# A change to a kernel

A Trainium2 kernel in raw Bass. Each change is traced through the code before it is run; then its result is given, and at the end why.

## The inputs

From the reference program:

~~~python
kernel_name = 'mk_seq_preln_d1_jaxref_r4_0067f9'
~~~

The reference program's inputs, by name, type and shape:

~~~text
L0_attn_x: float32 [2, 2048, 256]
L0_attn_in_proj_w: float32 [1024, 256]
L0_attn_conv_w: float32 [512, 1, 4]
L0_attn_conv_b: float32 [512]
L0_attn_x_proj_w: float32 [33, 512]
L0_attn_A_log: float32 [16]
L0_attn_D: float32 [512]
L0_attn_out_proj_w: float32 [256, 512]
L0_ffn_W_exp: float32 [256, 1024]
L0_ffn_b_exp: float32 [1024]
L0_ffn_up_weights: float32 [10, 512, 2, 2]
L0_ffn_up_bias: float32 [1024]
L0_ffn_down_weights: float32 [10, 512, 2, 2]
L0_ffn_W_con: float32 [1024, 256]
L0_ffn_b_con: float32 [256]
L0_ffn_down_bias: float32 [256]
~~~

## The kernel

This version passes the check below. Parts that the changes do not touch are left out, as marked.

~~~python
from contextlib import ExitStack
import concourse.bass as bass
from concourse import mybir
F32 = mybir.dt.float32
F32R = mybir.dt.float32r
PARTS = ("high", "low")
PASSES = ((0, 0), (0, 1), (1, 0))
ALU = mybir.AluOpType
ACT = mybir.ActivationFunctionType
AXIS_X = mybir.AxisListType.X
P = 128
BATCH = 2
LENGTH = 2048
DM = 256
DI = 512
NS = 16
TAPS = 4
HID = 1024
TILE = 512
TILES = LENGTH // TILE
GR = TILE // P
MB = DM // P
CB = DI // P
HB = HID // P
BL = 16
NB = P // BL
HALO = TAPS - 1
XD = 1 + 2 * NS
SLOT = 32
LOW = 7
HIGH = 3
# ... lines 32 to 49 stand in the diff
RING = 3
HRING = 2
FIRST_HALF_STEPS, VECTOR_STEPS = 50, 58
class Signal:
    def __init__(self, handle, count):
        self.handle, self.count, self.total = handle, count, BATCH * count
    def value(self, k, b, n, ago=0):
        return k * self.total + (b - ago) * self.count + n
class Banks:
    def __init__(self, nc, ctx, name, tiles, order):
# ... lines 60 to 62 left out
        self.place, self.products, self.takes = {}, [0] * len(tiles), [0] * len(tiles)
        for n, use in enumerate(order):
            bank = n % len(tiles)
            before = self.takes[bank]
            self.products[bank] += 1
            self.takes[bank] += TAKES.get(use[0], 1)
            self.place[use] = (bank, self.products[bank], before, self.takes[bank])
    def bank(self, use):
        return self.place[use][0]
    def value(self, k, use, ago, of):
        name, i, b = use
        place = self.place[(name, i, (b - ago) % BATCH)]
        total = (self.products if of == "written" else self.takes)[place[0]]
        n = place[{"written": 1, "free": 2, "read": 3}[of]]
        return place[0], (k + (b - ago) // BATCH) * total + n
# ... lines 78 to 80 left out
):
    ctx = ExitStack()
    with ctx:
        def sb(name, shape, dt=F32):
            return ctx.enter_context(nc.sbuf_tensor(name, shape, dt))
        def sem(name):
            return ctx.enter_context(nc.semaphore(name))
        with ExitStack() as under:
            low_w, paths, (wexpT, mixed) = (
                [under.enter_context(nc.sbuf_tensor(f"{name}{i}", shape, F32)) for i in range(2)]
                for name, shape in (("low_w", [P, 2 * HID]), ("paths", [P, HID]), ("mixed", [P, HB, DM + 1])))
        w_up = [sb(f"w_up_{part}", [P, MB, HID], F32R) for part in PARTS]
        hid = [sb(f"hid_{part}", [P, HRING, TILE], F32R) for part in PARTS]
        w_down = [sb(f"w_down_{part}", [P, HB, DM + 1], F32R) for part in PARTS]
        w_in = [sb(f"w_in_{part}", [P, MB, 2 * DI], F32R) for part in PARTS]
        w_x = sb("w_x", [P, CB, XD])
        w_out = sb("w_out", [P, CB, DM])
        bias_up = sb("bias_up", [P, HB])
        bias_out = sb("bias_out", [P, DM])
        taps = sb("taps", [P, CB, TAPS])
        tap_bias = sb("tap_bias", [P, CB])
        skip = sb("skip", [P, CB])
        rates = sb("rates", [P, NS])
        ident = sb("ident", [P, P])
        after = sb("after", [P, P])
# ... lines 106 to 115 left out
        x_in = [sb(f"x_in{b}", [P, GR, DM]) for b in range(BATCH)]
        xn1 = [sb(f"xn1_{b}", [P, GR, DM]) for b in range(BATCH)]
        xnT = [sb(f"xnT_{part}", [P, MB, TILE], F32R) for part in PARTS]
        xi = sb("xi", [P, CB, HALO + TILE])
        halo = [sb(f"halo{b}", [P, CB, HALO]) for b in range(BATCH)]
        xc = [sb(f"xc{b}", [P, CB, TILE]) for b in range(BATCH)]
        z = [sb(f"z{b}", [P, CB, TILE]) for b in range(BATCH)]
        x_tok = sb("x_tok", [P, GR, DI])
        state = [sb(f"state{b}", [P, DI]) for b in range(BATCH)]
        state_end = [sb(f"state_end{b}", [NS, DI]) for b in range(BATCH)]
# ... lines 126 to 151 left out
        yg = sb("yg", [P, CB, TILE])
        x1 = sb("x1", [P, GR, DM])
        x1b_xn2 = sb("x1b_xn2", [P, 2, GR, DM])
# ... lines 155 to 159 left out
        var_eps = sb("var_eps", [P, 2 * BATCH, GR])
        rstd = sb("rstd", [P, 2 * BATCH, GR])
        wide = [ctx.enter_context(nc.psum_tensor(f"wide{i}", [P, TILE], F32)) for i in range(RING)]
        small = [ctx.enter_context(nc.psum_tensor(f"small{i}", [P, TILE], F32)) for i in range(RING)]
        acc = ctx.enter_context(nc.psum_tensor("acc", [P, GR, DM], F32))
# ... lines 165 to 183 left out
        x_loaded = [sem(f"x_loaded{b}") for b in range(BATCH)]
        out_stored = Signal(sem("out_stored"), 16)
        var1 = Signal(sem("var1"), 1)
        rstd1 = Signal(sem("rstd1"), 1)
        norm1 = Signal(sem("norm1"), 1)
        var2 = Signal(sem("var2"), 1)
        rstd2 = Signal(sem("rstd2"), 1)
        norm2 = Signal(sem("norm2"), 1)
        halo_moved = Signal(sem("halo_moved"), 1)
# ... lines 193 to 199 stand in the diff
        dB_ready = Signal(sem("dB_ready"), 1)
        delta_ready = Signal(sem("delta_ready"), 1)
        gap_w_ready = Signal(sem("gap_w_ready"), 1)
        c_placed = Signal(sem("c_placed"), 1)
        bd_ready = Signal(sem("bd_ready"), 1)
        sums_ready = Signal(sem("sums_ready"), 1)
        decays_ready = Signal(sem("decays_ready"), 1)
        group_decay_ready = Signal(sem("group_decay_ready"), 1)
        gaps_ready = Signal(sem("gaps_ready"), 1)
        diag_gaps = Signal(sem("diag_gaps"), 1)
        diag_exp = Signal(sem("diag_exp"), 1)
        diag_summed = Signal(sem("diag_summed"), 1)
        c_start_ready = Signal(sem("c_start_ready"), 1)
        cbd_ready = Signal(sem("cbd_ready"), 1)
        b_end_ready = Signal(sem("b_end_ready"), 1)
        first_state = Signal(sem("first_state"), 1)
        states_ready = Signal(sem("states_ready"), 1)
        gated = Signal(sem("gated"), CB)
        x1b_ready = Signal(sem("x1b_ready"), 1)
        hid_high = Signal(sem("hid_high"), HB)
        hid_ready = Signal(sem("hid_ready"), HB)
        down_steps = Signal(sem("down_steps"), HB - 1)
        vector_steps = Signal(sem("vector_steps"), VECTOR_STEPS // BATCH)
        by_vector = [var1, norm1, var2, norm2, convolved, abs_ready, dB_ready, delta_ready, gap_w_ready, sums_ready,
                     gaps_ready, diag_summed, c_start_ready, cbd_ready, b_end_ready, states_ready, gated, hid_ready]
        by_scalar = [halo_moved, xi_copied, xc_ready, z_ready, exp_ready, decays_ready, group_decay_ready, diag_exp,
# ... lines 226 to 249 left out
        W1 = DM + 1
        flat = "p a b -> p (a b)"
        raw_in = xc[0][:, :, :].rearrange(flat).rearrange("p (e d) -> p e d", d=DM)
        raw_exp = xc[1][:, :, :].rearrange(flat).rearrange("p (m h) -> p m h", h=HID)
        raw_out = sb("raw_out", [P, MB, DI])
# ... lines 255 to 258 left out
        raw_con = yg[:, :, :].rearrange(flat).rearrange("p (g d) -> p g d", d=DM)
        con_mixed = x1b_xn2[:, :, :, :].rearrange("p a b d -> p (a b) d")
        high_w = [sb(f"high_w{i}", [P, HIGH, HB // 2, 4]) for i in range(2)]
        bias_raw = sb("bias_raw", [P, 2, DM])
        up_bias_sb = sb("up_bias_sb", [P, HB])
# ... lines 264 to 267 left out
        steps = [
            [("w_in", m, 0) for m in range(MB)],
            [("w_in", m, 1) for m in range(MB)],
# ... lines 271 to 283 left out
            [("w_up", m, h) for m in range(MB) for h in range(2)],
            [("w_down", q, 0) for q in range(4)],
        ]
        products = [product for step in steps for product in step]
        number = {product: n for n, product in enumerate(products)}
# ... lines 289 to 298 left out
        def mixing(i, stage):
            span, transposed = 2**stage, i == DOWN
            for g in range(HB):
# ... lines 302 to 317 left out
        def _(sp):
# ... lines 319 to 331 left out
            sp.dma_start(wexpT[:, :, DM], b_exp.rearrange("(g p) -> p g", p=P), allow_slow_non_contiguous=True).then_inc(s_loaded, 16)
# ... lines 333 to 349 left out
            with sp.Fori(1, TILES) as k:
                for b in range(BATCH):
                    load(k, b)
                for b in range(BATCH):
                    store(k, b)
            for b in range(BATCH):
# ... lines 356 to 358 left out
        def _(pool):
# ... lines 360 to 403 left out
            for b in range(BATCH):
# ... lines 405 to 424 left out
            def place_c(k, b):
                read(pool, k, "xdtok", 0, b)
                written(pool, k, "cb", 1, b, ago=1)
# ... lines 428 to 431 left out
            def mask_b(k, b):
                pool.wait_ge(dB_ready.handle, dB_ready.value(k, b, 1))
                written(pool, k, "bd", 0, b, ago=1)
# ... lines 435 to 445 left out
            def residual_with_bias(k, b):
                read(pool, k, "out", 1, b)
                pool.wait_ge(out_stored.handle, out_stored.value(k, b, 16, ago=1))
                pool.tensor_tensor(x1b, x1[:, :, :], bias_out[:, :].unsqueeze(1).to_broadcast([P, GR, DM]),
                                   ALU.add).then_inc(x1b_ready.handle, 1)
            def first_half(k, first=False):
                for b in range(BATCH):
                    place_c(k, b)
                    mask_b(k, b)
                    if b == 0:
                        diagonal_gaps(k, 0)
                        if first:
                            multiply_paths(DOWN, range(1, LOW))
                rstd_of(k, 0, BATCH, var2, rstd2)
            def second_half(k, last=False):
                residual_with_bias(k, 0)
                diagonal_gaps(k, 1)
                rstd_of(k, 1, BATCH + 1, var2, rstd2)
                residual_with_bias(k, 1)
                if not last:
                    for b in range(BATCH):
                        rstd_of(k + 1, b, b, var1, rstd1)
            multiply_paths(UP, range(1, LOW))
            first_half(1, first=True)
            with pool.Fori(1, TILES) as k:
                second_half(k)
                first_half(k + 1)
            second_half(TILES, last=True)
        @block.tensor
        def _(pe):
            def make(product):
# ... lines 477 to 485 left out
                elif name == "w_x":
                    pe.wait_ge(w_loaded["x_proj"], 16)
                    for g in range(CB):
                        last = pe.transpose(bank[:, g * XD:(g + 1) * XD], raw_x[:, g * P:(g + 1) * P], ident[0:XD, 0:XD])
                elif name == "w_out":
                    pe.wait_ge(w_loaded["out_proj"], 16)
                    for q in range(2):
                        for o in range(MB):
                            at = (q * MB + o) * P
                            last = pe.transpose(bank[:, at:at + P], raw_out[:, o, (2 * i + q) * P:(2 * i + q + 1) * P], ident[:, :])
                elif name == "wexpT":
                    pe.wait_ge(w_loaded["exp"], 16)
                    for g in range(2):
                        for m in range(MB):
                            at = (g * MB + m) * P
# ... lines 501 to 525 left out
                elif name == "w_up":
# ... lines 527 to 529 left out
                else:
                    pe.wait_ge(paths_ready, 2)
                    pe.wait_ge(mixed_up[DOWN], HIGH)
                    for g in range(2):
                        last = pe.matmul(bank[:, g * DM:(g + 1) * DM], paths[DOWN][:, (2 * i + g) * P:(2 * i + g + 1) * P],
                                         con_mixed[:, 2 * i + g, :], start=True, stop=True)
                last.then_inc(made, 1)
            def prepare(step):
                for product in steps[step]:
                    make(product)
                if step == 3:
                    for m in range(MB):
# ... lines 542 to 550 left out
                elif step == 16:
                    for q in range(4):
                        wait_taken(pe, ("w_down", q, 0))
            for banks in (WIDE, SMALL, ACC):
                for handle, total in zip(banks.written, banks.products):
# ... lines 556 to 558 left out
            def transposes(k, name, b, source, ready):
                for m in range(MB):
# ... lines 561 to 567 left out
            def in_projection(k, b, e):
                bank = tile_of("in", e, b)
                free(pe, k, "in", e, b)
                if e == 0:
                    for m in range(MB):
                        read(pe, k, "ln1T", m, b)
                for n, (m, w, x) in enumerate((m, w, x) for m in range(MB) for w, x in PASSES):
                    last = pe.matmul(bank[:, :], w_in[w][:, m, e * P:(e + 1) * P], xnT[x][:, m, :],
                                     start=n == 0, stop=n == MB * len(PASSES) - 1)
                mark_written(last, "in", e, b)
# ... lines 578 to 585 stand in the diff
                for c in range(GR):
                    bank = tile_of("xtok", c, b)
                    free(pe, k, "xtok", c, b)
                    for g in range(CB):
                        last = pe.transpose(bank[:, g * P:(g + 1) * P], xc[b][:, g, c * P:(c + 1) * P], ident[:, :])
                    mark_written(last, "xtok", c, b)
            def xd_tokens_first(k, b):
                bank = tile_of("xdtok", 0, b)
                free(pe, k, "xdtok", 0, b)
                read(pe, k, "xp", 0, b)
                for c in range(GR):
                    last = pe.transpose(bank[:, c * P:(c + 1) * P], xdT[:, c * P:(c + 1) * P], ident[:, :])
                mark_written(last, "xdtok", 0, b)
            def step_sums(k, b):
                bank = tile_of("sums", 0, b)
                free(pe, k, "sums", 0, b)
# ... lines 602 to 605 left out
                mark_written(pe.matmul(bank[:, 16:16 + GR * BL], in_block[:, :], d_place[:, :, :].rearrange(flat),
                                       start=True, stop=True), "sums", 0, b)
            def gap_products(k, b):
                bank = tile_of("gap", 0, b)
                free(pe, k, "gap", 0, b)
# ... lines 611 to 614 left out
                mark_written(last, "gap", 0, b)
# ... lines 616 to 622 left out
            def state_inputs(k, b):
# ... lines 624 to 626 left out
                for c in range(GR):
                    read(pe, k, "xtok", c, b)
# ... lines 629 to 632 left out
            def spread_c(k, b):
                for h in range(2):
                    bank = tile_of("cb", h, b)
                    free(pe, k, "cb", h, b)
                    if h == 0:
                        pe.wait_ge(c_placed.handle, c_placed.value(k, b, 1))
                    mark_written(pe.matmul(bank[:, :], in_block[:, :],
                                           c_place[:, 2 * h:2 * h + 2, :, :].rearrange("p c n u -> p (c n u)"),
                                           start=True, stop=True), "cb", h, b)
            def off_diagonal(k, b):
                bank = tile_of("moff", 0, b)
                free(pe, k, "moff", 0, b)
                read(pe, k, "bd", 0, b)
                read(pe, k, "cbd", 0, b)
# ... lines 647 to 649 left out
                mark_written(last, "moff", 0, b)
            def ssm_output(k, b, g):
                bank = tile_of("y", g, b)
                free(pe, k, "y", g, b)
                if g == 0:
                    read(pe, k, "moff", 0, b)
                    read(pe, k, "ct", 0, b)
# ... lines 657 to 663 left out
            def out_projection(k, b, h):
                bank = tile_of("out", h, b)
                free(pe, k, "out", h, b)
                if h == 0:
                    pe.wait_ge(gated.handle, gated.value(k, b, CB))
                for q in range(2):
                    c = 2 * h + q
                    for g in range(CB):
                        last = pe.matmul(bank[:, q * DM:(q + 1) * DM], yg[:, g, c * P:(c + 1) * P], w_out[:, g, :],
                                         start=g == 0, stop=g == CB - 1)
                mark_written(last, "out", h, b)
            def up(k, b, j):
                bank = tile_of("up", j, b)
                free(pe, k, "up", j, b)
                if j == 0:
                    for m in range(MB):
                        read(pe, k, "ln2T", m, b)
                for n, (m, w, x) in enumerate((m, w, x) for m in range(MB) for w, x in PASSES):
                    last = pe.matmul(bank[:, :], w_up[w][:, m, j * P:(j + 1) * P], xnT[x][:, m, :],
                                     start=n == 0, stop=n == MB * len(PASSES) - 1)
                mark_written(last, "up", j, b)
            def down(k, b, j):
# ... lines 686 to 688 left out
                for c in range(GR):
                    for n, (h, w) in enumerate(PASSES):
                        last = pe.matmul(acc[:, c, :], hid[h][:, j % HRING, c * P:(c + 1) * P], w_down[w][:, j, 0:DM],
                                         start=j == 0 and c % 2 == 0 and n == 0,
                                         stop=j == HB - 1 and n == len(PASSES) - 1, skip_group_check=True)
                if j == HB - 1:
# ... lines 695 to 697 left out
            def decayed_b(k, b):
                gap_products(k, b)
                transpose_groups(k, "bd", b, lambda c: bd_tok[:, c, :, :].rearrange(flat), bd_ready)
            def decayed_c_and_states(k, b):
                transpose_groups(k, "ct", b, lambda c: c_start[:, :, :].rearrange(flat)[:, c * P:(c + 1) * P], c_start_ready)
                transpose_groups(k, "cbd", b, lambda c: cbd_tok[:, c, :, :].rearrange(flat), cbd_ready)
                state_inputs(k, b)
            def ffn(k, b, first, last):
                for j in range(first, last):
                    up(k, b, j)
                    if j >= HRING:
                        down(k, b, j - HRING)
            def first_half(k, beside=lambda step: None):
                for e in range(8):
                    in_projection(k, 0, e)
                    if e % 2:
                        beside(2 + e // 2)
                transposes(k, "ln1T", 1, xn1[1], norm1)
                x_projection(k, 0)
                tokens_first(k, 0)
                beside(6)
                in_projection(k, 1, 0)
                in_projection(k, 1, 1)
                xd_tokens_first(k, 0)
                beside(7)
                in_projection(k, 1, 2)
                in_projection(k, 1, 3)
                beside(8)
                in_projection(k, 1, 4)
                step_sums(k, 0)
# ... lines 728 to 741 stand in the diff
                for g in range(CB):
# ... lines 743 to 767 stand in the diff
                ffn(k, 1, 0, HB)
                if not last:
                    transposes(k + 1, "ln1T", 0, xn1[0], norm1)
                down(k, 1, HB - 2)
                down(k, 1, HB - 1)
            prepare(0)
            transposes(1, "ln1T", 0, xn1[0], norm1)
            prepare(1)
            for m in range(MB):
                wait_taken(pe, ("w_in", m, 0))
            first_half(1, prepare)
            with pe.Fori(1, TILES) as k:
                second_half(k)
                first_half(k + 1)
            second_half(TILES, last=True)
        @block.scalar
        def _(act):
# ... lines 785 to 787 left out
            def receive(product):
# ... lines 789 to 791 left out
                if name in ("w_in", "w_up", "w_down"):
                    if name == "w_in":
                        target = w_in[0][:, i, h * 512:(h + 1) * 512]
                    elif name == "w_up":
                        target = w_up[0][:, i, h * 512:(h + 1) * 512]
                    else:
                        target = w_down[0][:, 2 * i:2 * i + 2, 0:DM]
                    act.activation(target, bank, ACT.Copy).then_inc(highs, 1)
                    return
                if name == "w_x":
                    ins = act.activation(w_x[:, :, :].rearrange(flat), bank[:, 0:CB * XD], ACT.Copy)
                elif name == "w_out":
                    ins = act.activation(w_out[:, 2 * i:2 * i + 2, :].rearrange(flat), bank, ACT.Copy)
                elif name == "wexpT":
                    ins = act.activation(wexpT[:, 2 * i:2 * i + 2, 0:DM], bank.rearrange("p (g m) -> p g m", m=DM), ACT.Copy)
# ... lines 807 to 815 left out
            def scale_blocks(i, n):
# ... lines 817 to 819 left out
                elif i == UP:
                    for g in range(HB - 2, HB):
# ... lines 822 to 838 left out
            def high_parts(k, name, b, last_use):
                written(act, k, *last_use)
                for m in range(MB):
                    take(k, name, m, b, xnT[0][:, m, :], tile_of(name, m, b)[:, :])
            def place_halo(k, b):
                act.wait_ge(convolved.handle, convolved.value(k, b, CB, ago=1))
# ... lines 845 to 847 left out
            def save_halo(k, b):
                act.wait_ge(xi_copied.handle, xi_copied.value(k, b, CB))
                act.activation(halo[b][:, :, :], xi[:, :, TILE:TILE + HALO], ACT.Copy).then_inc(halo_saved.handle, 1)
            def first_tap(k, b, e):
                bank = tile_of("in", e, b)
                if e == 0:
                    act.wait_ge(gated.handle, gated.value(k, b, CB, ago=2))
                    written(act, k, "xtok", GR - 1, b, ago=2)
                take(k, "in", e, b, xi[:, e, HALO:], bank[:, :], last=False).then_inc(xi_copied.handle, 1)
                mark_read(act.activation(xc[b][:, e, :], bank[:, :], ACT.Identity, bias=tap_bias[:, e:e + 1],
                                         scale=taps[:, e, TAPS - 1:TAPS]), "in", e, b)
# ... lines 859 to 866 stand in the diff
            def take_xd(k, b):
                written(act, k, "xdtok", 0, b, ago=1)
                take(k, "xp", 0, b, xdT[0:XD, :], tile_of("xp", 0, b)[0:XD, :])
            def take_x_tok(k, b, c):
                if c == 0:
                    written(act, k, "y", CB - 1, b, ago=1)
                take(k, "xtok", c, b, x_tok[:, c, :], tile_of("xtok", c, b)[:, :])
            def exp_abs(k, b):
                act.wait_ge(abs_ready.handle, abs_ready.value(k, b, 1))
                act.activation(soft[:, 1, :], soft[:, 0, :], ACT.Exp, scale=-1.0).then_inc(exp_ready.handle, 1)
            def exp_sums(k, b):
                act.wait_ge(sums_ready.handle, sums_ready.value(k, b, 1))
                act.activation(decays[:, :, :, :].rearrange("p a c n -> p (a c n)"),
                               sums_A[:, :, :].rearrange(flat), ACT.Exp).then_inc(decays_ready.handle, 1)
                read(act, k, "u", 0, b, ago=1)
                act.activation(group_decay[:, :], group_sum[:, :], ACT.Exp).then_inc(group_decay_ready.handle, 1)
            def exp_gaps(k, b):
                written(act, k, "moff", 0, b, ago=1)
                take(k, "gap", 0, b, b_hat[:, :], tile_of("gap", 0, b)[:, :], func=ACT.Exp)
            def take_c(k, b):
                written(act, k, "y", CB - 1, b, ago=1)
                take(k, "ct", 0, b, c_startT[:, :], tile_of("ct", 0, b)[:, :])
                written(act, k, "moff", 0, b, ago=1)
                take(k, "cbd", 0, b, c_hat[:, :], tile_of("cbd", 0, b)[:, :])
            def copy_first_state(k, b):
                read(act, k, "u", 0, b, ago=2)
                written(act, k, "y", CB - 1, b, ago=2)
                act.activation(state[b][0:NS, :], state_end[b][:, :], ACT.Copy).then_inc(first_state.handle, 1)
            def exp_diagonal(k, b):
                act.wait_ge(diag_gaps.handle, diag_gaps.value(k, b, 1))
                whole = diag[:, :, :, :].rearrange("p c n u -> p (c n u)")
                act.activation(whole, whole, ACT.Exp).then_inc(diag_exp.handle, 1)
            def gelu(k, b, j):
# ... lines 900 to 903 left out
                else:
                    act.wait_ge(down_steps.handle, down_steps.value(k, b, HB - 1, ago=1))
                take(k, "up", j, b, hid_f32[:, j % HRING, :], tile_of("up", j, b)[:, :], func=ACT.Gelu,
                     bias=bias_up[:, j:j + 1])
                read(act, k, "up", j, b)
                act.activation(hid[0][:, j % HRING, :], hid_f32[:, j % HRING, :], ACT.Copy).then_inc(hid_high.handle, 1)
            def first_half(k, beside=lambda step: None, scale=lambda i, n: None):
# ... lines 911 to 918 left out
                copy_z(k, 0, 4)
                copy_z(k, 0, 5)
                beside(4)
                silu_x(k, 0)
                copy_z(k, 0, 6)
                copy_z(k, 0, 7)
# ... lines 925 to 934 left out
                beside(7)
                scale(1, 0)
                first_tap(k, 1, 2)
                first_tap(k, 1, 3)
                save_halo(k, 1)
                beside(8)
                copy_z(k, 1, 4)
                exp_sums(k, 0)
                copy_z(k, 1, 5)
# ... lines 944 to 979 stand in the diff
                for j in range(HB):
                    gelu(k, 1, j)
                if not last:
                    high_parts(k + 1, "ln1T", 0, ("up", 7, 0, 1))
            prepare(0)
            high_parts(1, "ln1T", 0, ("up", 7, 0, 1))
            prepare(1)
            act.wait_ge(conv_loaded, 16 * CONV_LOADS)
            act.activation(rates[:, :], rates[:, :], ACT.Exp).then_inc(rates_exp, 1)
            act.wait_ge(zeroed, 1)
            first_half(1, prepare, scale_blocks)
            with act.Fori(1, TILES) as k:
                second_half(k)
                first_half(k + 1)
            second_half(TILES, last=True)
        @block.vector
        def _(dve):
# ... lines 997 to 1001 left out
            def norm_stats(k, b, slot, source, var, link):
# ... lines 1003 to 1009 left out
                dve.tensor_scalar(var_eps[:, slot, :], mean_var[:, :, 1], EPS, None, ALU.add).then_inc(var.handle, 1)
# ... lines 1011 to 1021 left out
            def low_part(product, low, high):
                high_count[0] += 1
                dve.wait_ge(highs, high_count[0])
                dve.tensor_tensor(low, bank_for(product), high.bitcast(F32), ALU.subtract)\
                    .then_inc(taken[number[product] % 2], 1)
            def low_of_in(h):
                for m in range(MB):
                    low_part(("w_in", m, h), *(w_in[part][:, m, h * 512:(h + 1) * 512] for part in (1, 0)))
            def constants():
                dve.wait_ge(masks_made, 2)
                dve.wait_ge(rates_exp, 1)
                dve.tensor_reduce(row_in_block[:, :], ident[:, :].rearrange("p (j u) -> p u j", u=BL), AXIS_X, ALU.add)
                dve.tensor_tensor(m_mat[:, 0:P], block_upto[:, :], ident[:, :], ALU.subtract)
                link_setup(dve.tensor_scalar(rates[:, :], rates[:, :], -1.0, None, ALU.mult))
                dve.tensor_reduce(later_in_block[:, :], m_mat[:, 0:P].rearrange("p (j u) -> p u j", u=BL), AXIS_X, ALU.add)
                dve.wait_ge(s_loaded, 16 * SMALL_LOADS)
                dve.tensor_tensor(bias_out[:, :], bias_raw[:, 0, :], bias_raw[:, 1, :], ALU.add)
                link_setup(dve.tensor_tensor(rate_before[:, :, :], before_block[:, :].unsqueeze(2).to_broadcast([P, NB, NS]),
                                       rates[:, :].unsqueeze(1).to_broadcast([P, NB, NS]), ALU.mult))
                dve.wait_ge(zeroed, 2)
            def add_blocks(i, n):
                stage, source, target = MIXES[i][n]
                dve.wait_ge(scaled[i], n + 1)
                for g, _, high, _, weight in mixing(i, stage):
                    ins = dve.scalar_tensor_tensor(target[:, g, :], source[:, high, :], weight, target[:, g, :],
                                                   ALU.mult, ALU.add)
                ins.then_inc(mixed_up[i], 1)
                if n == HIGH - 1:
# ... lines 1050 to 1061 stand in the diff
                for tap in range(TAPS - 2, -1, -1):
                    ins = dve.scalar_tensor_tensor(xc[b][:, e, :], xi[:, e, tap:tap + TILE], taps[:, e, tap:tap + 1],
                                                   xc[b][:, e, :], ALU.mult, ALU.add)
                    if tap:
                        link(ins)
                ins.then_inc(convolved.handle, 1)
            def low_parts(k, name, b):
                for m in range(MB):
                    read(dve, k, name, m, b, takes=1)
                    mark_read(dve.tensor_tensor(xnT[1][:, m, :], tile_of(name, m, b)[:, :],
                                                xnT[0][:, m, :].bitcast(F32), ALU.subtract), name, m, b)
            def low_hidden(k, b, *blocks):
                for j in blocks:
                    dve.wait_ge(hid_high.handle, hid_high.value(k, b, j + 1))
                    dve.tensor_tensor(hid[1][:, j % HRING, :], hid_f32[:, j % HRING, :],
                                      hid[0][:, j % HRING, :].bitcast(F32), ALU.subtract).then_inc(hid_ready.handle, 1)
            def take_x_tok(k, b, c):
                written(dve, k, "y", CB - 1, b, ago=1)
                written(dve, k, "xtok", c, b)
                mark_read(dve.tensor_copy(x_tok[:, c, :], tile_of("xtok", c, b)[:, :]), "xtok", c, b)
            def take_xd(k, b):
                dve.wait_ge(c_placed.handle, c_placed.value(k, b, 1, ago=1))
                written(dve, k, "xdtok", 0, b)
                mark_read(dve.tensor_copy(xd[:, :, :], tile_of("xdtok", 0, b)[:, :]
                                          .rearrange("p (c w) -> p c w", w=P)[:, :, 0:XD]), "xdtok", 0, b)
                read(dve, k, "xdtok", 0, b)
                dve.scalar_tensor_tensor(soft[:, 0, :], xd[:, :, 0], -1.0, xd[:, :, 0], ALU.mult, ALU.max)\
                    .then_inc(abs_ready.handle, 1)
            def softplus(k, b):
                den, inv, q, sq, p, log_half, relu = (soft[:, n, :] for n in range(2, 9))
                dve.wait_ge(exp_ready.handle, exp_ready.value(k, b, 1))
                link(dve.tensor_scalar(den, soft[:, 1, :], 2.0, None, ALU.add))
# ... lines 1094 to 1097 left out
                for c in ATANH:
                    link(dve.scalar_tensor_tensor(p, p, c, sq, ALU.add, ALU.mult))
                dve.tensor_scalar(relu, xd[:, :, 0], 0.0, None, ALU.max)
                link(dve.scalar_tensor_tensor(log_half, p, 1.0, q, ALU.add, ALU.mult))
                written(dve, k, "sums", 0, b, ago=1)
                link(dve.scalar_tensor_tensor(delta[:, :], log_half, 2.0, relu, ALU.mult, ALU.add))
# ... lines 1104 to 1111 left out
                written(dve, k, "gap", 0, b, ago=1)
# ... lines 1113 to 1116 left out
            def take_sums(k, b):
                bank = tile_of("sums", 0, b)
                written(dve, k, "sums", 0, b)
                dve.wait_ge(group_decay_ready.handle, group_decay_ready.value(k, b, 1, ago=1))
                dve.tensor_copy(group_sum[:, :], bank[:, 12:13])
                dve.tensor_tensor(sums_A[:, :, :], bank[:, 0:3 * GR].unsqueeze(2).to_broadcast([P, 3 * GR, NS]),
                                  rates[:, :].unsqueeze(1).to_broadcast([P, 3 * GR, NS]), ALU.mult)\
                    .then_inc(sums_ready.handle, 1)
                mark_read(dve.tensor_tensor(d_block[:, :, :], bank[:, 16:16 + GR * BL].rearrange("p (c u) -> p c u", u=BL),
                                            later_in_block[:, :].unsqueeze(1).to_broadcast([P, GR, BL]), ALU.mult),
                          "sums", 0, b)
                read(dve, k, "sums", 0, b)
                dve.wait_ge(diag_gaps.handle, diag_gaps.value(k, b, 1, ago=1))
                dve.tensor_tensor_scan(gaps[:, :, :].rearrange(flat), restart[:, :, :].rearrange(flat),
                                       d_block[:, :, :].rearrange(flat), 0.0, ALU.mult, ALU.add)\
                    .then_inc(gaps_ready.handle, 1)
            def weigh(k, b):
                dve.wait_ge(decays_ready.handle, decays_ready.value(k, b, 1))
                c_tok = xd[:, :, 1 + NS:XD]
                written(dve, k, "ct", 0, b, ago=1)
# ... lines 1137 to 1139 left out
                written(dve, k, "cbd", 0, b, ago=1)
# ... lines 1141 to 1146 left out
            def weigh_b(k, b):
                written(dve, k, "bd", 0, b)
                read(dve, k, "gap", 0, b)
                mark_read(dve.tensor_tensor(b_hat[:, :], b_hat[:, :], tile_of("bd", 0, b)[:, :], ALU.mult), "bd", 0, b)
            def advance_state(k, b):
# ... lines 1152 to 1154 left out
                written(dve, k, "y", CB - 1, b, ago=2)
                dve.wait_ge(first_state.handle, first_state.value(k, b, 1))
                for c in range(GR):
# ... lines 1158 to 1160 left out
                    ins = dve.scalar_tensor_tensor(to, before, group_decay[at:at + NS, :], bank[at:at + NS, :],
                                                   ALU.mult, ALU.add)
# ... lines 1163 to 1169 left out
            def weigh_diagonal(k, b):
                dve.wait_ge(diag_exp.handle, diag_exp.value(k, b, 1))
                link(dve.tensor_tensor(diag[:, :, :, :], diag[:, :, :, :],
                                       dB[:, :, :].unsqueeze(3).to_broadcast([P, GR, NS, BL]), ALU.mult))
                for h in range(2):
                    written(dve, k, "cb", h, b)
                    part = diag[:, 2 * h:2 * h + 2, :, :].rearrange("p c n u -> p (c n u)")
                    mark_read(dve.tensor_tensor(part, part, tile_of("cb", h, b)[:, :], ALU.mult), "cb", h, b)
                    read(dve, k, "cb", h, b)
                dve.tensor_reduce(diag_sum[:, :, :], diag[:, :, :, :].rearrange("p c n u -> p c u n"), AXIS_X, ALU.add)\
                    .then_inc(diag_summed.handle, 1)
                dve.wait_ge(diag_summed.handle, diag_summed.value(k, b, 1))
            def assemble(k, b):
                written(dve, k, "y", CB - 1, b, ago=1)
# ... lines 1184 to 1187 left out
                written(dve, k, "moff", 0, b)
                mark_read(dve.tensor_tensor(m_mat[:, :], m_mat[:, :], tile_of("moff", 0, b)[:, :], ALU.add), "moff", 0, b)
            def gate(k, b, g):
# ... lines 1191 to 1194 left out
                mark_read(dve.scalar_tensor_tensor(yg[:, g, :], xc[b][:, g, :], skip[:, g:g + 1],
                                                   tile_of("y", g, b)[:, :], ALU.mult, ALU.add), "y", g, b)
                read(dve, k, "y", g, b)
                dve.tensor_tensor(yg[:, g, :], yg[:, g, :], z[b][:, g, :], ALU.mult).then_inc(gated.handle, 1)
            def first_residual(k, b):
                dve.wait_ge(x1b_ready.handle, x1b_ready.value(k, b, 1, ago=1))
                for h in range(2):
                    written(dve, k, "out", h, b)
                    mark_read(dve.tensor_tensor(x1[:, 2 * h:2 * h + 2, :],
                                                tile_of("out", h, b)[:, :].rearrange("p (c d) -> p c d", d=DM),
                                                x_in[b][:, 2 * h:2 * h + 2, :], ALU.add), "out", h, b)
                    read(dve, k, "out", h, b)
            def second_norm(k, b):
# ... lines 1208 to 1218 stand in the diff
                dve.wait_ge(x1b_ready.handle, x1b_ready.value(k, b, 1))
                written(dve, k, "down", 0, b)
                mark_read(dve.tensor_tensor(x1b, acc[:, :, :], x1b, ALU.add), "down", 0, b)
            at = [None, 0]
            def link(ins):
# ... lines 1224 to 1230 stand in the diff
                low_parts(k, "ln1T", 1)
                take_x_tok(k, 0, 2)
                take_x_tok(k, 0, 3)
                take_xd(k, 0)
                convolve(k, 1, 0)
                softplus(k, 0)
# ... lines 1237 to 1249 stand in the diff
                for g in range(CB):
                    gate(k, 0, g)
                add(0, 1)
                take_x_tok(k, 1, 2)
                take_x_tok(k, 1, 3)
# ... lines 1255 to 1266 stand in the diff
                at[:] = [k, FIRST_HALF_STEPS]
                low_parts(k, "ln2T", 0)
                weigh_diagonal(k, 1)
                low_hidden(k, 0, 0, 1)
                assemble(k, 1)
# ... lines 1272 to 1291 stand in the diff
                assert last or at[1] == VECTOR_STEPS, at[1]
            def norm_of_first(b):
                dve.wait_ge(x_loaded[b], 16)
                norm_stats(1, b, b, x_in[b], var1, link_setup)
                normalise(1, b, b, x_in[b], xn1[b], rstd1, norm1)
                dve.wait_ge(norm1.handle, norm1.value(1, b, 1))
            norm_of_first(0)
            low_of_in(0)
            low_parts(1, "ln1T", 0)
# ... lines 1301 to 1303 left out
            first_half(1, add_blocks, low_of_ffn)
            with dve.Fori(1, TILES) as k:
                second_half(k)
                first_half(k + 1)
# ... lines 1308 to 1311 left out
_OUT = ((BATCH, LENGTH, DM), "float32")
# ... lines 1313 to 1328 left out
~~~

## The check

Each version is built for the chip and then run in the instruction-level simulator with its race detector on. The run must end, and the outputs must be finite and agree with the reference within bounds. A version can fail by a data race, a semaphore race, a deadlock, NaN or inf, wrong values, a read of memory that it has not written, or a refusal by the build. The simulator fills memory that was never written with NaN and refuses most reads of bytes that still belong to an earlier tile.

## Change 1, to the kernel above

~~~diff
--- before.py
+++ after.py
@@ -32,18 +32,19 @@
 EPS = 1e-5
 ATANH = [1 / 11, 1 / 9, 1 / 7, 1 / 5, 1 / 3]
 WIDE_ORDER = (
-    [("in", e, 0) for e in range(8)] + [("xp", 0, 0)] + [("in", e, 1) for e in range(8)] + [("xp", 0, 1)]
-    + [("y", g, 0) for g in range(CB)] + [("out", 0, 0), ("out", 1, 0)]
+    [("in", e, 0) for e in range(8)] + [("xp", 0, 0)] + [("in", e, 1) for e in range(6)] + [("xp", 0, 1)]
+    + [("y", g, 0) for g in range(CB)] + [("in", 6, 1), ("in", 7, 1), ("out", 0, 0), ("out", 1, 0)]
     + [("up", j, 0) for j in range(4)] + [("y", g, 1) for g in range(CB)]
-    + [("up", j, 0) for j in range(4, 6)] + [("out", 0, 1), ("out", 1, 1)]
-    + [("up", 6, 0), ("up", 7, 0)] + [("up", j, 1) for j in range(HB)]
+    + [("up", 4, 0), ("out", 0, 1), ("out", 1, 1)] + [("up", j, 0) for j in range(5, HB)]
+    + [("up", j, 1) for j in range(HB)]
 )
 SMALL_ORDER = (
     [("ln1T", m, b) for b in range(BATCH) for m in range(MB)]
-    + [("xtok", c, 0) for c in range(GR)] + [(name, 0, 0) for name in ("xdtok", "sums", "gap", "bd", "ct", "cbd", "u")]
-    + [("cb", 0, 0), ("cb", 1, 0), ("moff", 0, 0)]
-    + [("xtok", c, 1) for c in range(GR)] + [(name, 0, 1) for name in ("xdtok", "sums", "gap", "bd", "ct", "cbd", "u")]
-    + [("ln2T", m, 0) for m in range(MB)] + [("cb", 0, 1), ("cb", 1, 1), ("moff", 0, 1)]
+    + [("xtok", c, 0) for c in range(GR)] + [(name, 0, 0) for name in ("xdtok", "sums", "gap", "bd")]
+    + [("cb", 0, 0), ("cb", 1, 0)] + [(name, 0, 0) for name in ("ct", "cbd", "u", "moff")]
+    + [("xtok", c, 1) for c in range(GR)] + [(name, 0, 1) for name in ("xdtok", "sums", "gap", "bd")]
+    + [("cb", 0, 1), ("cb", 1, 1)] + [(name, 0, 1) for name in ("ct", "cbd", "u")]
+    + [("ln2T", m, 0) for m in range(MB)] + [("moff", 0, 1)]
     + [("ln2T", m, 1) for m in range(MB)]
 )
 TAKES = {"ln1T": 2, "ln2T": 2}
@@ -193,7 +194,7 @@
         halo_saved = Signal(sem("halo_saved"), 1)
         xi_copied = Signal(sem("xi_copied"), CB)
         convolved = Signal(sem("convolved"), CB)
-        xc_ready = Signal(sem("xc_ready"), 1)
+        xc_ready = Signal(sem("xc_ready"), CB)
         z_ready = Signal(sem("z_ready"), 1)
         abs_ready = Signal(sem("abs_ready"), 1)
         exp_ready = Signal(sem("exp_ready"), 1)
@@ -578,8 +579,8 @@
             def x_projection(k, b):
                 bank = tile_of("xp", 0, b)
                 free(pe, k, "xp", 0, b)
-                pe.wait_ge(xc_ready.handle, xc_ready.value(k, b, 1))
                 for g in range(CB):
+                    pe.wait_ge(xc_ready.handle, xc_ready.value(k, b, g + 1))
                     last = pe.matmul(bank[0:XD, :], w_x[:, g, :], xc[b][:, g, :], start=g == 0, stop=g == CB - 1)
                 mark_written(last, "xp", 0, b)
             def tokens_first(k, b):
@@ -728,14 +729,12 @@
                 in_projection(k, 1, 5)
                 beside(9)
                 decayed_b(k, 0)
-                in_projection(k, 1, 6)
                 beside(10)
-                in_projection(k, 1, 7)
+                x_projection(k, 1)
                 beside(11)
+                spread_c(k, 0)
                 decayed_c_and_states(k, 0)
                 beside(12)
-                spread_c(k, 0)
-                x_projection(k, 1)
                 beside(13)
                 off_diagonal(k, 0)
                 beside(14)
@@ -743,25 +742,27 @@
                     ssm_output(k, 0, g)
                 tokens_first(k, 1)
                 xd_tokens_first(k, 1)
+                in_projection(k, 1, 6)
+                in_projection(k, 1, 7)
                 out_projection(k, 0, 0)
-                out_projection(k, 0, 1)
                 beside(15)
                 step_sums(k, 1)
+                out_projection(k, 0, 1)
                 beside(16)
                 decayed_b(k, 1)
+                spread_c(k, 1)
                 decayed_c_and_states(k, 1)
             def second_half(k, last=False):
                 transposes(k, "ln2T", 0, xn2, norm2)
-                spread_c(k, 1)
                 ffn(k, 0, 0, 2)
                 off_diagonal(k, 1)
                 ffn(k, 0, 2, 4)
                 for g in range(CB):
                     ssm_output(k, 1, g)
-                ffn(k, 0, 4, 6)
+                ffn(k, 0, 4, 5)
                 out_projection(k, 1, 0)
                 out_projection(k, 1, 1)
-                ffn(k, 0, 6, HB)
+                ffn(k, 0, 5, HB)
                 transposes(k, "ln2T", 1, xn2, norm2)
                 down(k, 0, HB - 2)
                 down(k, 0, HB - 1)
@@ -859,8 +860,9 @@
             def copy_z(k, b, e):
                 take(k, "in", e, b, z[b][:, e - CB, :], tile_of("in", e, b)[:, :])
             def silu_x(k, b):
-                act.wait_ge(convolved.handle, convolved.value(k, b, CB))
-                act.activation(xc[b][:, :, :], xc[b][:, :, :], ACT.Silu).then_inc(xc_ready.handle, 1)
+                for e in range(CB):
+                    act.wait_ge(convolved.handle, convolved.value(k, b, e + 1))
+                    act.activation(xc[b][:, e, :], xc[b][:, e, :], ACT.Silu).then_inc(xc_ready.handle, 1)
             def silu_z(k, b):
                 read(act, k, "in", 7, b)
                 act.activation(z[b][:, :, :], z[b][:, :, :], ACT.Silu).then_inc(z_ready.handle, 1)
@@ -944,36 +946,36 @@
                 scale(1, 1)
                 beside(9)
                 exp_gaps(k, 0)
-                copy_z(k, 1, 6)
                 beside(10)
-                copy_z(k, 1, 7)
+                exp_diagonal(k, 0)
+                silu_x(k, 1)
                 beside(11)
-                exp_diagonal(k, 0)
                 take_c(k, 0)
                 copy_first_state(k, 0)
                 beside(12)
-                silu_x(k, 1)
                 silu_z(k, 0)
                 beside(13)
                 beside(14)
                 scale(0, 0)
                 scale(1, 2)
-                silu_z(k, 1)
                 scale(0, 1)
                 take_xd(k, 1)
                 take_x_tok(k, 1, 0)
                 take_x_tok(k, 1, 1)
                 exp_abs(k, 1)
+                copy_z(k, 1, 6)
+                copy_z(k, 1, 7)
                 scale(0, 2)
                 beside(15)
+                exp_sums(k, 1)
                 beside(16)
-                exp_sums(k, 1)
                 exp_gaps(k, 1)
                 take_c(k, 1)
                 copy_first_state(k, 1)
             def second_half(k, last=False):
+                exp_diagonal(k, 1)
                 high_parts(k, "ln2T", 0, ("in", 7, 1))
-                exp_diagonal(k, 1)
+                silu_z(k, 1)
                 for j in range(HB):
                     gelu(k, 0, j)
                 high_parts(k, "ln2T", 1, ("up", 7, 0))
@@ -1050,12 +1052,12 @@
                     dve.wait_ge(mixed_up[i], HIGH)
                 if (i, n) == (UP, HIGH - 1):
                     dve.tensor_tensor(bias_up[:, :], wexpT[:, :, DM], up_bias_sb[:, :], ALU.add)
-            def low_of_ffn():
-                for m in range(MB):
-                    for h in range(2):
-                        low_part(("w_up", m, h), *(w_up[part][:, m, h * 512:(h + 1) * 512] for part in (1, 0)))
-                for q in range(4):
-                    low_part(("w_down", q, 0), *(w_down[part][:, 2 * q:2 * q + 2, 0:DM] for part in (1, 0)))
+            def low_of_ffn(*chosen):
+                for name, i, h in chosen:
+                    if name == "w_up":
+                        low_part((name, i, h), *(w_up[part][:, i, h * 512:(h + 1) * 512] for part in (1, 0)))
+                    else:
+                        low_part((name, i, h), *(w_down[part][:, 2 * i:2 * i + 2, 0:DM] for part in (1, 0)))
             start(dve, [vector_steps])
             def convolve(k, b, e):
                 read(dve, k, "in", e, b)
@@ -1208,11 +1210,12 @@
                 norm_stats(k, b, BATCH + b, x1, var2, link)
                 written(dve, k, "ln2T", MB - 1, b, ago=1)
                 normalise(k, b, BATCH + b, x1, xn2, rstd2, norm2)
-            def first_norm(k, b, loaded):
+            def first_stats(k, b, loaded):
                 dve.wait_ge(x_loaded[b], loaded)
                 dve.wait_ge(norm2.handle, norm2.value(k, 1, 1))
                 dve.wait_ge(norm1.handle, norm1.value(k + 1, b, 0))
                 norm_stats(k + 1, b, b, x_in[b], var1, link)
+            def first_normalise(k, b):
                 written(dve, k, "ln1T", MB - 1, b)
                 normalise(k + 1, b, b, x_in[b], xn1[b], rstd1, norm1)
             def final(k, b):
@@ -1224,7 +1227,7 @@
                 at[1] += 1
                 ins.then_inc(vector_steps.handle, 1)
                 dve.wait_ge(vector_steps.handle, vector_steps.value(at[0], 0, at[1]))
-            def first_half(k, add=lambda i, n: None, weights_in_parts=lambda: None):
+            def first_half(k, add=lambda i, n: None, weights_in_parts=lambda *products: None):
                 at[:] = [k, 0]
                 for e in range(CB):
                     convolve(k, 0, e)
@@ -1237,13 +1240,13 @@
                 convolve(k, 1, 1)
                 add(1, 0)
                 convolve(k, 1, 2)
+                take_sums(k, 0)
                 convolve(k, 1, 3)
-                take_sums(k, 0)
                 add(1, 1)
                 weigh(k, 0)
                 weigh_b(k, 0)
+                weigh_diagonal(k, 0)
                 advance_state(k, 0)
-                weigh_diagonal(k, 0)
                 assemble(k, 0)
                 add(0, 0)
                 add(1, 2)
@@ -1255,12 +1258,13 @@
                 take_xd(k, 1)
                 softplus(k, 1)
                 add(0, 2)
-                weights_in_parts()
+                weights_in_parts(("w_up", 0, 0), ("w_up", 0, 1), ("w_up", 1, 0), ("w_up", 1, 1))
+                take_sums(k, 1)
+                weights_in_parts(*(("w_down", q, 0) for q in range(4)))
                 first_residual(k, 0)
-                second_norm(k, 0)
-                take_sums(k, 1)
                 weigh(k, 1)
                 weigh_b(k, 1)
+                second_norm(k, 0)
                 advance_state(k, 1)
                 assert at[1] == FIRST_HALF_STEPS, at[1]
             def second_half(k, last=False):
@@ -1272,20 +1276,21 @@
                 low_hidden(k, 0, 2, 3)
                 for g in range(CB):
                     gate(k, 1, g)
-                low_hidden(k, 0, 4, 5)
+                low_hidden(k, 0, 4)
                 first_residual(k, 1)
-                low_hidden(k, 0, 6)
                 second_norm(k, 1)
-                low_hidden(k, 0, 7)
+                low_hidden(k, 0, 5, 6, 7)
                 low_parts(k, "ln2T", 1)
                 final(k, 0)
-                low_hidden(k, 1, 0, 1, 2)
-                if not last:
-                    first_norm(k, 0, k * 16 + 16)
-                low_hidden(k, 1, 3, 4)
-                if not last:
-                    first_norm(k, 1, k * 16 + 16)
-                low_hidden(k, 1, 5, 6, 7)
+                low_hidden(k, 1, 0, 1)
+                for b in range(BATCH):
+                    if not last:
+                        first_stats(k, b, k * 16 + 16)
+                    low_hidden(k, 1, 2 * b + 2)
+                    if not last:
+                        first_normalise(k, b)
+                    low_hidden(k, 1, 2 * b + 3)
+                low_hidden(k, 1, 6, 7)
                 if not last:
                     low_parts(k + 1, "ln1T", 0)
                 final(k, 1)
~~~

### Trace

1. The hunks in order:
   - WIDE_ORDER and SMALL_ORDER: new bank sequences over the three `wide` and three `small` PSUM tiles. `("cb", 0/1, b)` now comes before `ct`, `cbd`, `u`.
   - `xc_ready`: count 1 becomes CB = 4.
   - `x_projection`: one wait per group g.
   - PE `first_half`: xp(1) earlier, `spread_c` before `decayed_c_and_states` for both b, in(6,1) and in(7,1) after xdtok(1), out(1,0) after sums(1).
   - PE `second_half`: `spread_c(k, 1)` removed, ffn split at 5.
   - ACT `silu_x`: four activations, each on `convolved` e + 1.
   - ACT `first_half`/`second_half`: `copy_z`, `silu_x`, `silu_z`, `exp_diagonal`, `exp_sums` moved.
   - DVE `low_of_ffn`: takes a list of products.
   - DVE `first_norm`: split into `first_stats` and `first_normalise`.
   - DVE `first_half`: `take_sums`, `weigh_diagonal(k, 0)`, `second_norm(k, 0)` moved.
   - DVE `second_half`: `low_hidden` and residual order changed.

2. Does WIDE_ORDER still match PE issue? PE issues in 0–7 (0), xp 0, in 0–5 (1), xp 1, y 0–3 (0), in 6, 7 (1), out 0, 1 (0), up 0–3, y (1), up 4, out (1), up 5–7, then up (1). The list is the same, with 46 entries as before. Per-bank totals are recomputed in `Banks`, so this closes on `self.place[use]`.

3. Does SMALL_ORDER match PE issue? With indices: ln1T 0–3, xtok(0) 4–7, xdtok 8, sums 9, gap 10, bd 11, cb 12–13, ct 14, cbd 15, u 16, moff 17, xtok(1) 18–21, xdtok 22, sums 23, gap 24, bd 25, cb 26–27, ct 28, cbd 29, u 30, ln2T(0) 31–32, moff 33, ln2T(1) 34–35. PE issues `decayed_b`, `spread_c`, then ct, cbd, u, so the orders agree.

4. `xc_ready` with CB: `silu_x` makes four increments per (k, b), and PE waits for value(k, b, g + 1) before group g. Activation e waits for `convolved` e + 1, whose increment is on the last tap of e (`ins.then_inc(convolved.handle, 1)`). Increments come from one engine in order. Other users of `xc_ready`, if any, are in left-out lines. `tokens_first` follows `x_projection` on PE, which has already waited for all four. This closes.

5. Bank reuse for b = 0. `bank = n % len(tiles)`, and `small` has RING = 3 tiles. cbd (15) shares bank 0 with cb(0) (12). u (16) shares bank 1 with cb(1) (13). `free` is the "free" value `before`, the number of takes of all earlier uses of that bank. So PE's cbd(0) waits for cb(0, 0) to be taken. The only take of cb is `mark_read(... tile_of("cb", h, b) ...)` in DVE `weigh_diagonal`.
   - DVE order is now `weigh(k, 0)`, `weigh_b(k, 0)`, `weigh_diagonal(k, 0)`, `advance_state(k, 0)`.
   - `weigh_diagonal(k, 0)` needs `diag_exp`; ACT runs `exp_diagonal(k, 0)` before `take_c(k, 0)`. It depends on pool `diagonal_gaps(k, 0)`, fed by `take_sums(k, 0)`.
   - spread_c(0) needs `c_placed`, made by pool `place_c(k, 0)` earlier.
   
   Nothing here waits on cbd or u. b = 0 proceeds because `weigh_diagonal` was moved ahead of `advance_state`.

6. The same question for b = 1. cb(0, 1) is index 26, bank 26 % 3 = 2. cbd(1) is index 29, bank 2. cb(1, 1) is 27, bank 0. u(1) is 30, bank 0. Takes on bank 2 before index 29: index 2 gives 2 (TAKES of ln1T), and 5, 8, 11, 14, 17, 20, 23, 26 give one each, for 10 in total. With cb(0, 1) untaken the count stands at 9, and PE's cbd(1) waits for the tenth. For u(1), index 27 likewise is the last earlier take of bank 0.

   Who takes cb(0, 1)? `weigh_diagonal(k, 1)` on DVE. Where is it? In `second_half`: `low_parts(k, "ln2T", 0)`, then `weigh_diagonal(k, 1)`. Before that, the tail of `first_half` runs `weigh(k, 1)`, `weigh_b(k, 1)`, `second_norm(k, 0)`, `advance_state(k, 1)`, and the assert.

7. What does `advance_state(k, 1)` need? It reads `bank[at:at + NS, :]`, the state inputs u(1). PE produces u(1) in `state_inputs(k, b)`, the last call of `decayed_c_and_states(k, 1)`, after `transpose_groups(k, "cbd", ...)`. The wait lines 1152–1154 are left out, but either way a correct read of u must follow its write. Even without that wait, the next DVE call, `low_parts(k, "ln2T", 0)`, has the printed line `read(dve, k, name, m, b, takes=1)`, placed before `weigh_diagonal(k, 1)`. That needs ACT's `high_parts(k, "ln2T", 0, ...)`, whose input is PE's `transposes(k, "ln2T", 0, ...)`, issued after cbd(1) and u(1).

8. Could PE pass cbd(1) anyway? `transpose_groups` has its body left out, but each other producer has `free(pe, k, ...)` at its head, and without it cb(0, 1) would be overwritten before being read. Could PE reorder? The Trainium skill says only LDWEIGHTS are pulled ahead, with MATMULs in program order, and a wait on PE's queue holds what follows. So the cycle is:
   - PE at cbd(1) waits for DVE's take of cb(0, 1).
   - DVE has `weigh_diagonal(k, 1)` behind `advance_state(k, 1)` and `low_parts(k, "ln2T", 0)`.
   - Both of those need PE work behind cbd(1).

9. Was the cycle absent before the change? The old order had ct, cbd, u, ln2T, then cb(1), with `spread_c(k, 1)` in `second_half`. There cbd followed gap, bd and ct, so it reused the bank of gap, which ACT takes. The cycle is new. It is met in `first_half(1)` at k = 1, on every schedule.

10. Remaining places, briefly.
   - Pool: `mask_b(k, 1)` comes before `rstd_of(k, 0, ...)`, so moving `second_norm(k, 0)` after `weigh_b(k, 1)` does not block bd(1).
   - ACT: `exp_diagonal(k, 1)` needs pool `diagonal_gaps(k, 1)` after `residual_with_bias(k, 0)`, fed by DVE's `first_residual(k, 0)` and the previous stores. No cycle.
   - Wide ring: up 5 reuses up 4's bank, and `gelu(k, 0, 4)` needs down 2, issued in `ffn(k, 0, 4, 5)`. up 6 reuses out(0, 1), taken by `first_residual(k, 1)` after `low_hidden(k, 0, 4)`. No cycle.
   - `low_of_ffn`: same eight products in the same order, so the `highs` count is unchanged.
   - Step counts: each linked call stays in its half, so 50 and 58 hold.

11. Weighing: the certain fault is the wait cycle among cbd(1), `advance_state(k, 1)`/`low_parts` and `weigh_diagonal(k, 1)`, reached in the first tile. No race or wrong value is found ahead of it. The b = 0 side was reordered to avoid this and the b = 1 side was not. The forecast is that the engines stop waiting on each other.

Verdict before the run: it deadlocks (chance of passing: 4 in 100).

### Result

The version deadlocked.

~~~text
DeadlockException: Deadlock detected!
simulate(): machine quiescent with 7 timeline(s) still parked — deadlock:
  Core 0: ACT waits for PE, PE waits for ACT.
  The program has branches, so an instruction said to be still to come may never run.
  Core 0: ACT is stuck at I-2502 (Activation, kernel.py:836): small2_written (Sem108) is 21 and must be >= 22. PE I-890 (Matmult, kernel.py:622) would add 1, but comes 4 instructions after I-886, where PE is stuck; 14 more instructions would add to it.
  Core 0: PE is stuck at I-886 (EventSemaphore, just before kernel.py:622): small2_read (Sem111) is 24 and must be >= 25. ACT I-2502 (Activation, kernel.py:836) would add 1, but ACT is stuck at it; 20 more instructions would add to it.
  Core 0: SP is stuck at I-4225 (FusedRegOps, just before kernel.py:345): wide1_read (Sem104) is 23 and must be >= 27. ACT I-2553 (Activation, kernel.py:836) would add 1, but comes 20 instructions after I-2502, where ACT is stuck; 21 more instructions would add to it.
  Core 0: DVE is stuck at I-3415 (EventSemaphore, just before kernel.py:1163): small0_written (Sem106) is 22 and must be >= 23. PE I-900 (Matmult, kernel.py:631) would add 1, but comes 11 instructions after I-886, where PE is stuck; 13 more instructions would add to it.
  Core 0: PL is stuck at I-276 (TensorTensor, kernel.py:379): var2 (Sem120) is 3 and must be >= 4. DVE I-3550 (TensorScalarPtr, kernel.py:1012) would add 1, but comes 63 instructions after I-3415, where DVE is stuck; 2 more instructions would add to it.
~~~

## Trying a fix

Steps 6 to 8 found it. PE's I-886 needs `small2_read` 25, that is 15 + 10, for cbd(1), and has 24; DVE's I-3415 waits for u(1). The repair takes cb(0, 1) before `advance_state(k, 1)`, with its exponential ahead of `take_c(k, 1)`, as b = 0 does.

~~~diff
--- before.py
+++ after.py
@@ -51,5 +51,5 @@
 RING = 3
 HRING = 2
-FIRST_HALF_STEPS, VECTOR_STEPS = 50, 58
+FIRST_HALF_STEPS, VECTOR_STEPS = 51, 58
 class Signal:
     def __init__(self, handle, count):
@@ -971,8 +971,8 @@
                 beside(16)
                 exp_gaps(k, 1)
+                exp_diagonal(k, 1)
                 take_c(k, 1)
                 copy_first_state(k, 1)
             def second_half(k, last=False):
-                exp_diagonal(k, 1)
                 high_parts(k, "ln2T", 0, ("in", 7, 1))
                 silu_z(k, 1)
@@ -1266,4 +1266,5 @@
                 weigh_b(k, 1)
                 second_norm(k, 0)
+                weigh_diagonal(k, 1)
                 advance_state(k, 1)
                 assert at[1] == FIRST_HALF_STEPS, at[1]
@@ -1271,5 +1272,4 @@
                 at[:] = [k, FIRST_HALF_STEPS]
                 low_parts(k, "ln2T", 0)
-                weigh_diagonal(k, 1)
                 low_hidden(k, 0, 0, 1)
                 assemble(k, 1)
~~~

`weigh_diagonal(k, 1)` now frees both cb banks without needing cbd(1) or u(1). It stays behind `second_norm(k, 0)`, which Pool needs before `diagonal_gaps(k, 1)`. Its one `link` crosses the half boundary, so the first count becomes 51 and the total stays 58. The risk is a left-out wait or a later fault that the deadlock hid; the printed waits show no new cycle, so a pass is likely. Chance of passing: 86 in 100.

The patched version passed the check.

The run confirms that taking cb(0, 1) and cb(1, 1) before `advance_state(k, 1)` ends the deadlock, and that 51 and 58 fit the build's assert; the patched version was not run on a chip. It cures the fault and keeps the early `spread_c(k, 1)`. It gives up an overlap: `take_c(k, 1)` and `advance_state(k, 1)` now follow Pool's `residual_with_bias(k, 0)` and `diagonal_gaps(k, 1)`. For b = 0 the order was already right.

## Why change 1 failed

The rule comes from the kernel's own `Banks` and `free`: a bank is free only after every earlier use on it has been taken. Before the change, cb(0, 1) and cb(1, 1) stood behind cbd(1), u(1) and ln2T(0), so nothing ahead of `weigh_diagonal(k, 1)` waited for their takes.

A chip would hang too (not run): the Trainium skill's hang page lists unsatisfiable semaphore waits as a cause.

The trace in hindsight. The forecast of the trace was right, and steps 6 to 8 decided it. Step 7 left open which wait stops DVE, resting on left-out lines; `small0_written` at 22 of 23 points to u(1). The report pairs PE with ACT because ACT's I-2502 would also add to `small2_read`, but its wait for `small2_written` 22, that is 12 + 10, shows that it is the take of cbd(1) itself. The take that PE lacks is DVE's take of cb(0, 1). Step 8 inferred the `free` in `transpose_groups`, whose body is left out; the wait before that function's transposes, at the count recomputed for cbd(1), supports it. Step 10's claim about `gelu` and down 2 also rested on left-out lines. Its claim that Pool and ACT could go on fits Pool waiting for `var2` 4, beyond `diagonal_gaps(k, 1)`. The patched version relies on that: its ACT waits for those gaps before `take_c(k, 1)`, and it passed.

To carry over. When uses of a rotating PSUM ring are reordered, find the previous use of each bank and its taker. Then check that the taking engine reaches that take without waiting, directly or through another engine, on PE work that sits behind the reuse, separately for each batch index.
